# A change to a kernel

A Trainium2 kernel in raw Bass. Each change is traced through the code before it is run; then its result is given, and at the end why.

## The inputs

From the reference program:

~~~python
kernel_name = 'mk_conv_attn_hybrid_d4_conv_nchw512_r4_16571d'
~~~

The reference program's inputs, by name, type and shape:

~~~text
x: float32 [16, 128, 16, 16]
L0_conv_memory: float32 [256, 128]
L1_conv_w1: float32 [384, 128]
L1_conv_b1: float32 [384]
L1_conv_wa: float32 [128, 128]
L1_conv_ba: float32 [128]
L1_conv_wb: float32 [384, 128]
L1_conv_bb: float32 [384]
L1_conv_w2: float32 [128, 128]
L1_conv_b2: float32 [128]
L2_attn_wq: float32 [128, 128]
L2_attn_wk: float32 [128, 128]
L2_attn_wv: float32 [128, 128]
L2_attn_wo: float32 [128, 16]
L2_ffn_gate_w: float32 [16, 128]
L2_ffn_wg: float32 [16, 512, 128]
L2_ffn_wu: float32 [16, 512, 128]
L2_ffn_wd: float32 [16, 128, 512]
L2_ffn_swg: float32 [256, 128]
L2_ffn_swu: float32 [256, 128]
L2_ffn_swd: float32 [128, 256]
L3_attn_w_qkv: float32 [384, 128]
L3_attn_w_out: float32 [128, 128]
L3_ffn_W_router: float32 [128, 8]
L3_ffn_W1: float32 [8, 128, 512]
L3_ffn_b1: float32 [8, 512]
L3_ffn_W2: float32 [8, 512, 128]
L3_ffn_b2: float32 [8, 128]
~~~

## The kernel

This version passes the check below. Parts that the changes do not touch are left out, as marked.

~~~python
from contextlib import ExitStack
import concourse.bass as bass
from concourse import mybir
import numpy as np
F32 = mybir.dt.float32
BF16 = mybir.dt.bfloat16
I32 = mybir.dt.int32
U32 = mybir.dt.uint32
ALU = mybir.AluOpType
ACT = mybir.ActivationFunctionType
AX = mybir.AxisListType
P = 128
C = 128
B, HH, WW = 16, 16, 16
T = HH * WW
NT = B * T // P
MEM = 256
NH, HD = 8, 16
BH = B * NH
class Space:
    def __init__(self, nc, ctx, spent):
        self.nc, self.ctx, self.spent = nc, ctx, spent
        self.sems = []
        ctx.callback(self.give_back)
    def sb(self, name, shape, dt=F32):
        return self.ctx.enter_context(self.nc.sbuf_tensor(name, shape, dt))
    def ps(self, name, shape, dt=F32):
        return self.ctx.enter_context(self.nc.psum_tensor(name, shape, dt))
    def sem(self, name):
        self.sems.append(self.nc.alloc_semaphore(name))
        return self.sems[-1]
    def give_back(self):
        self.spent += self.sems
# ... lines 34 to 77 left out
        def _(sp):
            sp.dma_start(mem_rows[:], memory.rearrange("(m p) c -> p m c", p=P)).then_inc(mem_in, 16)
            for i in range(4):
                sp.dma_start(keep.xc[:, 4 * i:4 * i + 4, :],
                             x[4 * i:4 * i + 4].rearrange("b c h w -> c b (h w)")).then_inc(x_in[i], 16)
        @block.gpsimd
        def _(pool):
            pool.memset(keep.ident[:], 0.0).then_inc(const_ready, 1)
            pool.memset(keep.group4[:], 0.25).then_inc(const_ready, 1)
            pool.memset(keep.ones[:], 1.0).then_inc(const_ready, 1)
            pool.wait_ge(const_ready, 3)
            pool.affine_select(out=keep.ident[:], in_=keep.ident[:], compare_op=ALU.not_equal, fill=1.0,
                               base=0, pattern=[[-1, P]], channel_multiplier=1).then_inc(const_ready, 1)
            v = keep.group4[:].rearrange("p (g k) -> p g k", k=4)
            pool.affine_select(out=v, in_=v, compare_op=ALU.is_ge, fill=0.0,
                               base=0, pattern=[[-4, 32], [0, 4]], channel_multiplier=1).then_inc(const_ready, 1)
            pool.wait_ge(const_ready, 5)
            pool.affine_select(out=v, in_=v, compare_op=ALU.is_ge, fill=0.0,
                               base=3, pattern=[[4, 32], [0, 4]], channel_multiplier=-1).then_inc(const_ready, 1)
        @block.scalar
        def _(act):
            act.wait_ge(mem_len, 2)
            act.activation(mem_norm[:, 2:4], mem_norm[:, 0:2], ACT.Sqrt).then_inc(mem_len, 1)
            norm_scalar(act, g)
        @block.vector
        def _(dve):
            dve.wait_ge(mem_in, 16)
            for m in range(2):
                dve.tensor_tensor_reduce(mem_sq[:, m, :], mem_rows[:, m, :], mem_rows[:, m, :], 1.0, 0.0,
                                         ALU.mult, ALU.add, mem_norm[:, m:m + 1]).then_inc(mem_len, 1)
            dve.wait_ge(mem_len, 3)
            dve.tensor_scalar(mem_norm[:, 0:2], mem_norm[:, 2:4], 1e-12, None, ALU.max).then_inc(mem_len, 1)
            dve.wait_ge(mem_len, 4)
            dve.reciprocal(mem_norm[:, 2:4], mem_norm[:, 0:2]).then_inc(mem_len, 1)
            dve.wait_ge(mem_len, 5)
            for m in range(2):
                dve.tensor_scalar(mem_rows[:, m, :], mem_rows[:, m, :], mem_norm[:, 2 + m:3 + m], None,
                                  ALU.mult).then_inc(mem_step, 1)
            for i in range(4):
                dve.wait_ge(x_in[i], 16)
                with dve.Fori(4 * i, 4 * i + 4) as b:
                    dve.bn_stats(keep.bn[:, b, :], keep.xc[:, b, :]).then_inc(bn_done, 1)
            dve.wait_ge(mem_turned, 1)
            dve.tensor_copy(keep.mem_t[:], ps_mem[:, 0:MEM]).then_inc(mem_step, 1)
            dve.wait_ge(bn_done, B)
            norm_vector(dve, g, keep)
        @block.tensor
        def _(pe):
            pe.wait_ge(const_ready, 6)
            pe.wait_ge(mem_step, 2)
            for m in range(2):
                last = pe.transpose(ps_mem[:, m * P:(m + 1) * P], mem_rows[:, m, :], keep.ident[:])
            last.then_inc(mem_turned, 1)
            norm_tensor(pe, g, keep)
class norm_space:
    def __init__(self, nc, s, name):
        self.mv = s.sb(name + "_mv", [P, B, 2])
        self.both = s.sb(name + "_both", [P, 2, B])
        self.sq = s.sb(name + "_sq", [P, B])
        self.group = s.sb(name + "_group", [P, 2, B])
        self.gvar = s.sb(name + "_gvar", [P, B])
        self.gstd = s.sb(name + "_gstd", [P, B])
        self.ps = s.ps(name + "_ps", [P, 512])
        self.aggregated = s.sem(name + "_aggregated")
        self.channel = s.sem(name + "_channel")
        self.summed = s.sem(name + "_summed")
        self.step = s.sem(name + "_step")
        self.rstd = s.sem(name + "_rstd")
# ... lines 146 to 205 left out
        def _(act):
            def norm(b, u, early):
                if not early:
                    act.wait_ge(similar, b - 1)
                act.activation(xn[:, u].rearrange("p a b -> p (a b)"), keep.xc[:, b, :], ACT.Identity,
                               bias=keep.shift[:, bass.ds(b, 1)], scale=keep.rstd[:, bass.ds(b, 1)]).then_inc(normed, 1)
            def square(b, u, early):
                act.wait_ge(normed, b + 1)
                if not early:
                    act.wait_ge(similar, b - 1)
                act.activation(sq[:, u], xn[:, u], ACT.Square).then_inc(squared, 1)
            def length_out(b, u, early):
                act.wait_ge(similar, b + 1)
                if not early:
                    act.wait_ge(least_ready, b - 1)
                act.activation(length[:, u, :], ps_len[u][:, 0:2], ACT.Sqrt).then_inc(len_ready, 1)
            lagged(act, B, 2, [(3, length_out), (1, square), (0, norm)])
            norm_scalar(act, g)
        @block.tensor
        def _(pe):
            def compare(b, u, early):
                pe.wait_ge(squared, b + 1)
                if not early:
                    pe.wait_ge(indexed, 2 * (b - 1))
                    pe.wait_ge(len_ready, b - 1)
                for h in range(2):
                    pe.matmul(ps_sim[u][:, h, :], xn[:, u, h, :], keep.mem_t[:], start=True, stop=True)
                for h in range(2):
                    last = pe.matmul(ps_len[u][:, h:h + 1], sq[:, u, h, :], keep.ones[:, 0:1], start=True, stop=True)
                last.then_inc(similar, 1)
            def turn(b, u, early):
                pe.wait_ge(masked, 2 * b + 2)
                if not early:
                    pe.wait_ge(added, b - 1)
                for h in range(2):
                    last = pe.transpose(ps_row[u][:, h * P:(h + 1) * P], rowm[:, u, h, :], keep.ident[:])
                last.then_inc(turned, 1)
            lagged(pe, B, 2, [(7, turn), (2, compare)])
            norm_tensor(pe, g, keep)
        @block.gpsimd
        def _(pool):
            def gather(b, u, early):
                pool.wait_ge(indexed, 2 * b + 2)
                if not early:
                    pool.wait_ge(masked, 2 * (b - 1))
                pool.sem_inc(keep.waited)
                for h in range(2):
                    pool.indirect_dma_start(row[:, u, h, :], None, memory,
                                            bass.IndirectOffsetOnAxis(where[:, u, h, 0:1], 0)).then_inc(gathered[2 * u + h], 16)
            pool.memset(zero[:], 0.0).then_inc(zeroed, 1)
            lagged(pool, B, 2, [(4, gather)])
        @block.sync
        def _(sp):
            rows = xs_dram.rearrange("(a p b) c -> a p (b c)", p=P, b=8)
            sp.wait_ge(zeroed, 1)
            for i in range(rows.shape[0]):
                sp.dma_start(rows[i], zero[:]).then_inc(slots_stored, 16)
            sp.wait_ge(slots_stored, 16 * rows.shape[0])
# ... lines 264 to 310 left out
    def __init__(self, keep):
        self.bn, self.rstd, self.shift = keep.bn, keep.rstd2, keep.shift2
SHIFTS = [(0, 1), (2, 1), (1, 0), (1, 2), (1, 1)]
DOWN, UP, RIGHT, LEFT, STAY = range(5)
BRANCH_SHIFT = [[DOWN, UP, RIGHT, LEFT], [RIGHT, LEFT, DOWN, UP], [STAY] * 4]
GATE_OF_SHIFT = [0, 0, 1, 1, 2]
Q = 32
# ... lines 318 to 360 left out
        def _(sp):
            for dst, src in ((w1t[:], w1_t), (wat[:], wa_t), (wbt[:], wb_t), (keep.w2t[:], w2_t),
                             (b1s[:], b1), (bas[:], ba),
                             (bbs[:], bb), (b2s[:], b2)):
                sp.dma_start(dst, src).then_inc(w_in, 16)
            sp.wait_ge(zeroed, 1)
            for k in range(2):
                for q in range(4):
                    sp.dma_start(keep.w1s[Q * q:Q * q + Q, BRANCH_SHIFT[k][q], :],
                                 w1_rows[k * C + Q * q:k * C + Q * q + Q, :]).then_inc(rows_in, 16)
            sp.dma_start(keep.w1s[:, STAY, :], w1_rows[2 * C:3 * C, :]).then_inc(rows_in, 16)
            sp.wait_ge(rows_in, 16 * 9)
        @block.gpsimd
        def _(pool):
            pool.memset(keep.w1s[:], 0.0).then_inc(zeroed, 1)
        @block.scalar
        def _(act):
            with act.Fori(0, B) as b:
                act.activation(pad[:, b, 1:17, 1:17], keep.xc[:, b, :].rearrange("p (h w) -> p h w", w=WW),
                               ACT.Identity, bias=keep.shift2[:, bass.ds(b, 1)],
                               scale=keep.rstd2[:, bass.ds(b, 1)]).then_inc(padded, 1)
            act.wait_ge(hid_ps, 1)
            act.activation(hidden[:], ps_hid[:, 0:B], ACT.Gelu, bias=bas[:, 0:1]).then_inc(hid_sb, 1)
            act.wait_ge(soft, 6)
            act.activation(gate[:], hat[:], ACT.Exp).then_inc(exped, 1)
# ... lines 386 to 437 left out
        def _(pe):
            pe.wait_ge(w_in, 16 * 8)
            pe.wait_ge(summed, 11)
            for q in range(4):
                for k in range(3):
                    last = pe.matmul(ps_pool[Q * q:Q * q + Q, 0:B], w1t[:, k * C + Q * q:k * C + Q * q + Q],
                                     sums[:, BRANCH_SHIFT[k][q], :], start=(k == 0), stop=(k == 2))
            last.then_inc(pool_ps, 1)
            pe.wait_ge(pool_sb, 3)
            pe.matmul(ps_hid[:, 0:B], wat[:], pooled[:], start=True, stop=True).then_inc(hid_ps, 1)
            pe.wait_ge(hid_sb, 1)
            for k in range(3):
                last = pe.matmul(ps_hat[:, k * B:(k + 1) * B], wbt[:, k * C:(k + 1) * C], hidden[:], start=True, stop=True)
            last.then_inc(hat_ps, 1)
            pe.wait_ge(soft, 18)
            pe.matmul(ps_bias[:, 0:B], keep.w2t[:], mixed[:], start=True, stop=True).then_inc(bias_ps, 1)
def shifted_convolution(nc, top, keep):
    with ExitStack() as ctx:
# ... lines 456 to 467 left out
        turned = s.sem("cv_turned")
        stored = s.sem("cv_stored")
        counted = s.sem("cv_counted")
        block = ctx.enter_context(nc.Block())
        @block.vector
        def _(dve):
            def gate(b, u, early):
                if not early:
                    dve.wait_ge(joined, b - 1)
                for k in range(3):
                    dve.tensor_scalar(w2g[:, u, k, :], keep.w2t[:], keep.gate[:, k, bass.ds(b, 1)], None,
                                      ALU.mult).then_inc(gated, 1)
            def add(b, u, early):
                dve.wait_ge(shifted, b + 1)
                if not early:
                    dve.wait_ge(turned, b - 1)
                dve.scalar_tensor_tensor(xnew[:, u].rearrange("p a b -> p (a b)"), ps_z[u][:, 0:T],
                                         keep.zbias[:, bass.ds(b, 1)], keep.xc[:, b, :], ALU.add, ALU.add).then_inc(added, 1)
            def count(b, u, early):
                dve.wait_ge(stored, b + 1)
                for h in range(2):
                    dve.bn_stats(keep.tbn[:, 2 * b + h, :], keep.t[:, 2 * b + h, :]).then_inc(counted, 1)
            lagged(dve, B, 2, [(7, count), (4, add), (0, gate)])
        @block.scalar
        def _(act):
            def copy(b, u, early):
                act.wait_ge(joined, b + 1)
                if not early:
                    act.wait_ge(shifted, b - 1)
                act.activation(both[:, u, 0:4, :], ps_both[u][:, 0, :].rearrange("p (a b) -> p a b", b=C), ACT.Copy).then_inc(copied, 1)
                act.activation(both[:, u, 4, :], ps_both[u][:, 1, 0:C], ACT.Copy).then_inc(copied, 1)
            def store(b, u, early):
                act.wait_ge(turned, b + 1)
                act.activation(keep.t[:, bass.ds(2 * b, 2), :], ps_t[u][:, 0:T].rearrange("p (a b) -> p a b", b=C),
                               ACT.Copy).then_inc(stored, 1)
            lagged(act, B, 2, [(6, store), (2, copy)])
        @block.tensor
        def _(pe):
# ... lines 506 to 521 left out
            def turn(b, u, early):
                pe.wait_ge(added, b + 1)
                if not early:
                    pe.wait_ge(stored, b - 1)
                for h in range(2):
                    last = pe.transpose(ps_t[u][:, h * P:(h + 1) * P], xnew[:, u, h, :], keep.ident[:])
                last.then_inc(turned, 1)
            lagged(pe, B, 2, [(5, turn), (3, shift), (1, join)])
class TokenNorm:
    def __init__(self, s, keep, name, first=0, end=NT, eps=1e-5):
        self.keep, self.first, self.end, self.eps = keep, first, end, eps
        self.mv = s.sb(name + "_mv", [P, end - first, 2])
        self.var = s.sb(name + "_var", [P, end - first])
        self.aggregated = s.sem(name + "_aggregated")
        self.varied = s.sem(name + "_varied")
        self.rooted = s.sem(name + "_rooted")
        self.inverted = s.sem(name + "_inverted")
        self.ready = s.sem(name + "_ready")
# ... lines 540 to 553 left out
def soft_projections(nc, top, wqkv, wo, q_dram, keep):
    NG = 3 * NH
# ... lines 556 to 594 left out
        def _(sp):
            sp.dma_start(w[:], wqkv).then_inc(w_in, 16)
            sp.dma_start(wos[:], wo).then_inc(w_in, 16)
            for i in range(4):
                sp.wait_ge(unpacked, 3 * NT // 4 * (i + 1))
                part = slice(i * B * T // 4, (i + 1) * B * T // 4)
                sp.dma_start(q_dram[:, part], q_t[:, part]).then_inc(q_out, 16)
            sp.wait_ge(q_out, 64)
# ... lines 603 to 684 left out
            def turn(j, u, early):
                pe.wait_ge(normed, j + 1)
                if not early:
                    pe.wait_ge(xt_ready, j - 1)
                pe.transpose(ps_x[u][:, 0:P], xn[:, u, :], keep.ident[:]).then_inc(turned, 1)
# ... lines 690 to 709 left out
QUARTER = 64
GROUP = 4
NGROUP = T // GROUP
PER_Q = QUARTER // GROUP
ZR = 3
QX = 3
PAIRS = B // 2
def rosa_attention(nc, top, q_dram, keep):
    with ExitStack() as ctx:
# ... lines 719 to 768 left out
        U = len(units)
# ... lines 770 to 772 left out
        def by_dve(n):
            return units[n][0] is None or units[n][0] < PER_Q
# ... lines 775 to 780 left out
        def units_at(g):
            return [n for n in range(U) if units[n][0] == g]
        def items_before(q):
            return sum(units[n][0] is None or units[n][0] < PER_Q * q for n, _ in items)
# ... lines 785 to 900 left out
                act.wait_ge(bias_ready, g + 1)
                for i in range(GROUP):
                    n = GROUP * g + i + 1
                    act.activation(z[:, g % ZR, i, 0:n], z[:, g % ZR, i, 0:n], ACT.Exp, bias=bias[:, g % 2, i:i + 1],
                                   scale=10.0).then_inc(exped, 1)
            for n in range(B):
                hold(n, 0)
            act.wait_ge(cleared, 3)
            for g in range(NGROUP):
                if g >= 2:
                    back(g - 2)
                for n in units_at(g):
                    for k in units[n][3]:
                        hold(n, k)
                exp(g)
            back(NGROUP - 2)
            back(NGROUP - 1)
        @block.vector
        def _(dve):
            def scan(r):
                g, i = divmod(r, GROUP)
                nk = chunks[g // PER_Q]
                if i == 0:
                    dve.wait_ge(row_turned, g + 1)
                if r == 0:
                    dve.wait_ge(cleared, 3)
                else:
                    dve.wait_ge(scanned, r)
                if r >= 2:
                    dve.wait_ge(peaked, r - 1)
                at = i * nk * P
                dve.scalar_tensor_tensor(y[:, r % 2, 1:r + 2], y[:, (r + 1) % 2, 0:r + 1], 1.0,
                                         ps_row[g % 2][:, at // 512, at % 512:at % 512 + r + 1],
                                         ALU.add, ALU.mult).then_inc(scanned, 1)
            def add_prior(r):
                g, i = divmod(r, GROUP)
                if i == 0 and g >= ZR:
                    dve.wait_ge(back_turned, back_no[g - ZR, chunks[(g - ZR) // PER_Q] - 1] + 1)
                if i == 0 and g >= 2:
                    dve.wait_ge(exped, GROUP * (g - 1))
                dve.wait_ge(prior_ready, r + 1)
                dve.wait_ge(scanned, r + 1)
                dve.tensor_tensor_reduce(z[:, g % ZR, i, 0:r + 1], y[:, r % 2, 1:r + 2], prior[:, r % 4, 0:r + 1],
                                         1.0, -3.0e38, ALU.add, ALU.max, peak[:, g % 2, i:i + 1]).then_inc(peaked, 1)
            def back(g):
                q = g // PER_Q
                for k in range(chunks[q]):
                    no = back_no[g, k]
                    if no % 2 == 1:
                        dve.wait_ge(back_turned, no + 1)
                        r = GROUP * g % QUARTER
                        dve.tensor_copy(held[place[q][k]][:, r:r + GROUP, :].rearrange("p a b -> p (a b)"),
                                        ps_back[1][:]).then_inc(back_dve, 1)
            def scale(q, m):
                n = PAIRS * q + m
                rows = slice(QUARTER * (q % 2), QUARTER * (q % 2) + QUARTER)
                sums = sum_buffer(q, m)[rows, 0:2 * NH * (HD + 1)].rearrange("p (i h d) -> p i h d", i=2, d=HD + 1)
                dve.wait_ge(summed, n + 1)
                dve.reciprocal(inv[rows, n % 2], sums[:, :, :, HD]).then_inc(inverted, 1)
                dve.wait_ge(inverted, n + 1)
                if n >= 2:
                    dve.wait_ge(added, n - 1)
                dve.tensor_tensor(o[rows, n % 2], sums[:, :, :, 0:HD],
                                  inv[rows, n % 2, :, :, None].to_broadcast([QUARTER, 2, NH, HD]), ALU.mult).then_inc(scaled, 1)
            def count(q, m):
                if q % 2 == 0:
                    return
                dve.wait_ge(added, PAIRS * q + m + 1)
                for b in (2 * m, 2 * m + 1):
                    j = 2 * b + q // 2
                    dve.bn_stats(keep.tbn[:, j, :], keep.t[:, j, :]).then_inc(counted, 1)
            for n in range(B):
                spread(dve, n, qx_dve)
            for n in units_at(0):
                spread(dve, n, qx_dve)
            for g in range(NGROUP):
                for i in range(GROUP):
                    scan(GROUP * g + i)
                    if g or i:
                        add_prior(GROUP * g + i - 1)
                    if i == 0 and g:
                        dve.wait_ge(peaked, GROUP * g)
                        dve.tensor_scalar(bias[:, (g - 1) % 2, :], peak[:, (g - 1) % 2, :], -10.0, None, ALU.mult).then_inc(bias_ready, 1)
                    if i == 1:
                        for q, m in (sums_at(g - 1) if g else []):
                            scale(q, m)
                if g >= 2:
                    back(g - 2)
                for q, m in (sums_at(g - 3) if g >= 3 else []):
                    count(q, m)
                for n in units_at(g + 1):
                    if by_dve(n):
                        spread(dve, n, qx_dve)
            add_prior(T - 1)
            dve.wait_ge(peaked, T)
            dve.tensor_scalar(bias[:, (NGROUP - 1) % 2, :], peak[:, (NGROUP - 1) % 2, :], -10.0, None, ALU.mult).then_inc(bias_ready, 1)
            back(NGROUP - 2)
            back(NGROUP - 1)
            for q, m in last_sums:
                scale(q, m)
                if m:
                    count(q, m - 1)
            count(3, PAIRS - 1)
        @block.sync
        def _(sp):
            for n in range(U):
                _, q, b, _ = units[n]
                if n >= 4:
                    wait_spread(sp, n - 4)
                at = T * b + QUARTER * q
                sp.dma_start(q_in[:, n % 4, :], q_dram[:, at:at + QUARTER]).then_inc(q_loaded[n % 4], 16)
        @block.gpsimd
        def _(pool):
            def position(r):
                if r >= 4:
                    pool.wait_ge(peaked, r - 3)
                pool.tensor_scalar(prior[:, r % 4, 0:r + 1], iota[:, 0:r + 1], 1.0 / (r + 1), None, ALU.mult).then_inc(prior_ready, 1)
            def add(q, m):
                n = PAIRS * q + m
                rows = slice(QUARTER * (q % 2), QUARTER * (q % 2) + QUARTER)
                pool.wait_ge(prior_ready, priors)
                pool.wait_ge(qx_pool, expanded)
                pool.wait_ge(scaled, n + 1)
                j = 4 * m + q // 2
                at = keep.t[rows, j:j + 3:2, :].rearrange("p i (h d) -> p i h d", d=HD)
                pool.tensor_tensor(at, at, o[rows, n % 2], ALU.add).then_inc(added, 1)
            pool.memset(z[:].rearrange("p a b c -> p (a b c)"), 0.0).then_inc(cleared, 1)
            pool.memset(y[:].rearrange("p a b -> p (a b)"), 0.0).then_inc(cleared, 1)
            pool.iota(iota_i, pattern=[[1, T]], base=0, channel_multiplier=0).then_inc(iota_ready, 1)
            pool.wait_ge(iota_ready, 1)
            pool.tensor_copy(iota[:], iota_i).then_inc(iota_ready, 1)
            pool.wait_ge(iota_ready, 2)
            pool.memset(bias[:].rearrange("p a b -> p (a b)"), 0.0).then_inc(cleared, 1)
            for r in range(GROUP):
                position(r)
            for g in range(NGROUP):
                if g + 1 < NGROUP:
                    for i in range(GROUP):
                        position(GROUP * (g + 1) + i)
                for n in units_at(g + 1):
                    if not by_dve(n):
                        spread(pool, n, qx_pool)
                priors = min(GROUP * (g + 2), T)
                expanded = sum(not by_dve(n) and units[n][0] <= g + 1 for n in range(U))
                for q, m in (sums_at(g - 1) if g else []):
                    add(q, m)
                    pool.wait_ge(added, PAIRS * q + m + 1)
            for q, m in last_sums:
                add(q, m)
                pool.wait_ge(added, PAIRS * q + m + 1)
TOPK = 2
LOT = 4
HID = 512
KC = HID // P
SLOTS = 80 * P
XR = 4
class Moe:
    def __init__(self, s, name, experts, swiglu):
        self.name, self.n, self.swiglu = name, experts, swiglu
        self.tiles = (B * T * TOPK // P + experts) // 2 * 2
        self.up = [s.sb(f"{name}_up{i}", [P, experts, HID]) for i in range(2 if swiglu else 1)]
        self.down = s.sb(f"{name}_down", [P, experts, KC, C])
        if not swiglu:
            self.b1 = s.sb(f"{name}_b1", [P, experts, KC])
            self.b2 = s.sb(f"{name}_b2", [P, experts, C])
        self.slot = s.sb(f"{name}_slot", [P, NT, TOPK], U32)
        self.weight = s.sb(f"{name}_weight", [P, TOPK, NT])
        self.of_tile = s.sb(f"{name}_of_tile", [P, self.tiles], I32)
        self.up_in = [s.sem(f"{name}_up_in{i}") for i in range(2)]
        self.down_in = s.sem(f"{name}_down_in")
def load_experts(sp, m, up, down, b1=None, b2=None):
    half = m.n // 2
    for lot in range(2):
        part = slice(lot * half, (lot + 1) * half)
        for dst, src in zip(m.up, up):
            sp.dma_start(dst[:, part], src[:, part]).then_inc(m.up_in[lot], 16)
        sp.dma_start(m.down[:, part], down[:, part]).then_inc(m.down_in, 16)
    if b1 is not None:
        sp.dma_start(m.b1[:], b1).then_inc(m.down_in, 16)
        sp.dma_start(m.b2[:], b2[None, :, :].to_broadcast([P, m.n, C])).then_inc(m.down_in, 16)
def route(nc, top, m, router, loads, xn, keep):
    E, N = m.n, NT * m.n
    name = m.name
    with ExitStack() as ctx:
        s = Space(nc, ctx, keep.spent)
        def sb(what, shape, dt=F32):
            return s.sb(f"{name}_{what}", shape, dt)
        def sem(what):
            return s.sem(f"{name}_{what}")
        w = sb("router", [P, E])
        xt = sb("xt", [P, 2, LOT, P])
        lg = sb("lg", [P, NT, E])
        low = sb("low", [P, NT, E])
        pick = [sb(f"pick{k}", [P, NT, E]) for k in range(TOPK)]
        both = sb("both", [P, NT, E])
        tmp = sb("tmp", [P, NT, E])
        run = [sb(f"run{i}", [P, E, NT]) for i in range(2)]
        own = sb("own", [P, E, NT])
        at = sb("at", [P, NT])
        inv = sb("inv", [P, NT])
        idx = sb("idx", [P, NT])
        slot_f = sb("slot_f", [P, NT, TOPK])
        order_i = sb("order_i", [P, E], I32)
        order = sb("order", [P, E])
        number_i = sb("number_i", [P, m.tiles], I32)
        number = sb("number", [P, m.tiles])
        before = sb("before", [P, P])
        count = sb("count", [P, E])
        whole_i = sb("whole_i", [P, E], I32)
        whole = sb("whole", [P, E])
        end = [sb(f"end{i}", [P, E]) for i in range(2)]
        first = sb("first", [P, E])
        passed = sb("passed", [P, m.tiles, E])
        of_f = sb("of_f", [P, m.tiles])
        norm_of = TokenNorm(s, keep, name + "_norm")
        ps_x = [s.ps(f"{name}_ps_x{i}", [P, 512]) for i in range(2)]
        ps_l = [s.ps(f"{name}_ps_l{i}", [P, 512]) for i in range(2)]
        ps_in = s.ps(f"{name}_ps_in", [P, 512])
        ps_all = s.ps(f"{name}_ps_all", [P, 512])
        w_in, const = sem("w_in"), sem("const")
        normed, turned, xt_ready, logits, lg_ready = (sem(x) for x in ("normed", "turned", "xt_ready", "logits", "lg_ready"))
        step, exped, ranked = sem("step"), sem("exped"), sem("ranked")
        block = ctx.enter_context(nc.Block())
        @block.sync
        def _(sp):
            sp.dma_start(w[:], router).then_inc(w_in, 16)
            loads(sp)
        @block.gpsimd
        def _(pool):
            pool.memset(before[:], 1.0).then_inc(const, 1)
            pool.iota(order_i[:], pattern=[[1, E]], base=-64, channel_multiplier=0).then_inc(const, 1)
            pool.iota(number_i[:], pattern=[[1, m.tiles]], base=0, channel_multiplier=0).then_inc(const, 1)
            pool.wait_ge(const, 3)
            pool.affine_select(out=before[:], in_=before[:], compare_op=ALU.is_gt, fill=0.0, base=0,
                               pattern=[[1, P]], channel_multiplier=-1).then_inc(const, 1)
            pool.tensor_copy(order[:], order_i[:]).then_inc(const, 1)
            pool.tensor_copy(number[:], number_i[:]).then_inc(const, 1)
        @block.scalar
        def _(act):
            def norm(j, u, early):
                act.activation(xn[:, j, :], keep.t[:, j, :], ACT.Identity, bias=keep.tshift[:, bass.ds(j, 1)],
                               scale=keep.tscale[:, bass.ds(j, 1)]).then_inc(normed, 1)
            norm_of.root(act)
            act.wait_ge(norm_of.ready, 1)
            in_turn(act, NT, 2, norm)
            act.wait_ge(step, 2)
            act.activation(lg[:], lg[:], ACT.Exp).then_inc(exped, 1)
        @block.tensor
        def _(pe):
            def turn(n):
                pe.wait_ge(normed, LOT * (n + 1))
                if n >= 2:
                    pe.wait_ge(xt_ready, n - 1)
                for i in range(LOT):
                    last = pe.transpose(ps_x[n % 2][:, i * P:(i + 1) * P], xn[:, LOT * n + i, :], keep.ident[:])
                last.then_inc(turned, 1)
            def project(n):
                pe.wait_ge(xt_ready, n + 1)
                if n >= 2:
                    pe.wait_ge(lg_ready, n - 1)
                for i in range(LOT):
                    last = pe.matmul(ps_l[n % 2][:, i * E:(i + 1) * E], xt[:, n % 2, i, :], w[:], start=True, stop=True)
                last.then_inc(logits, 1)
            pe.wait_ge(w_in, 16)
            for n in range(NT // LOT):
                turn(n)
                if n:
                    project(n - 1)
            project(NT // LOT - 1)
            pe.wait_ge(ranked, 1)
            pe.wait_ge(const, 6)
            pe.matmul(ps_in[:, 0:N], before[:], both[:].rearrange("p a b -> p (a b)"), start=True, stop=True).then_inc(ranked, 1)
            pe.matmul(ps_all[:, 0:N], keep.ones[:], both[:].rearrange("p a b -> p (a b)"), start=True, stop=True).then_inc(ranked, 1)
        @block.vector
        def _(dve):
            def x_out(n, u, early):
                dve.wait_ge(turned, n + 1)
                if not early:
                    dve.wait_ge(logits, n - 1)
                dve.tensor_copy(xt[:, u].rearrange("p a b -> p (a b)"), ps_x[u][:]).then_inc(xt_ready, 1)
            def logits_out(n, u, early):
                dve.wait_ge(logits, n + 1)
                dve.tensor_copy(lg[:, bass.ds(LOT * n, LOT), :],
                                ps_l[u][:, 0:LOT * E].rearrange("p (a b) -> p a b", b=E)).then_inc(lg_ready, 1)
            norm_of.collect(dve)
            norm_of.finish(dve)
            lagged(dve, NT // LOT, 2, [(0, x_out), (1, logits_out)])
            dve.wait_ge(lg_ready, NT // LOT)
            dve.wait_ge(const, 6)
            done = [0]
            def then(ins):
                ins.then_inc(step, 1)
                done[0] += 1
                dve.wait_ge(step, done[0])
            def over(v):
                return v[:, :, None].to_broadcast([P, NT, E])
            orders = order[:, None, :].to_broadcast([P, NT, E])
            then(dve.tensor_reduce(at[:], lg[:], AX.X, ALU.max))
            then(dve.tensor_tensor(lg[:], lg[:], over(at), ALU.subtract))
            dve.wait_ge(exped, 1)
            then(dve.tensor_reduce(at[:], lg[:], AX.X, ALU.add))
            then(dve.reciprocal(inv[:], at[:]))
            then(dve.tensor_tensor(lg[:], lg[:], over(inv), ALU.mult))
            for k in range(TOPK):
                then(dve.tensor_reduce(m.weight[:, k, :], lg[:], AX.X, ALU.max))
                then(dve.tensor_tensor(tmp[:], lg[:], over(m.weight[:, k, :]), ALU.is_equal))
                then(dve.tensor_tensor(low[:], tmp[:], orders, ALU.mult))
                then(dve.tensor_reduce(idx[:], low[:], AX.X, ALU.min))
                then(dve.tensor_tensor(pick[k][:], orders, over(idx), ALU.is_equal))
                if k == 0:
                    then(dve.scalar_tensor_tensor(lg[:], pick[0][:], -4.0, lg[:], ALU.mult, ALU.add))
# ... lines 1212 to 1238 left out
                                   own[:].rearrange("p e j -> p j e"), ALU.add))
            for k in range(TOPK):
                then(dve.tensor_tensor(tmp[:], both[:], pick[k][:], ALU.mult))
                then(dve.tensor_reduce(slot_f[:, :, k], tmp[:], AX.X, ALU.add))
            then(dve.tensor_copy(m.slot[:], slot_f[:]))
            then(dve.tensor_tensor(passed[:], number[:, :, None].to_broadcast([P, m.tiles, E]),
                                   ends[:, None, :].to_broadcast([P, m.tiles, E]), ALU.is_ge))
            then(dve.tensor_reduce(of_f[:], passed[:], AX.X, ALU.add))
            then(dve.tensor_scalar(of_f[:], of_f[:], float(E - 1), None, ALU.min))
            then(dve.tensor_copy(m.of_tile[:], of_f[:]))
def dispatch(nc, top, m, xs_dram, xn, shared, keep):
    with ExitStack() as ctx:
        s = Space(nc, ctx, keep.spent)
        sent = [s.sem(f"{m.name}_sent{i}") for i in range(4)]
        if shared is not None:
            up, down = shared
            H = up.shape[1] // 2
            HC = H // P
            ws = s.sb("sh_up", [P, 2 * H])
            wd = s.sb("sh_down", [P, HC, C])
            xs = s.sb("sh_xs", [P, 2, C])
            xt = s.sb("sh_xt", [P, 2, P])
            act_g = s.sb("sh_act", [P, 2, H])
            hid = s.sb("sh_hid", [P, 2, H])
            ht = s.sb("sh_ht", [P, 2, HC, P])
            ps_x = [s.ps(f"sh_ps_x{i}", [P, 512]) for i in range(2)]
            ps_u = [s.ps(f"sh_ps_u{i}", [P, 512]) for i in range(2)]
            ps_h = [s.ps(f"sh_ps_h{i}", [P, 512]) for i in range(2)]
            ps_y = [s.ps(f"sh_ps_y{i}", [P, 512]) for i in range(2)]
            w_in, staged, turned, xt_ready, upped, silued, multiplied, h_turned, ht_ready, downed, added = (
                s.sem("sh_" + x) for x in ("w_in", "staged", "turned", "xt_ready", "upped", "silued", "multiplied",
                                           "h_turned", "ht_ready", "downed", "added"))
        block = ctx.enter_context(nc.Block())
        @block.gpsimd
        def _(pool):
            for j in range(NT):
                for k in range(TOPK):
                    n = TOPK * j + k
                    pool.indirect_dma_start(xs_dram, bass.IndirectOffsetOnAxis(m.slot[:, j, k:k + 1], 0),
                                            xn[:, j, :], None).then_inc(sent[n % 4], 16)
            for i in range(4):
                pool.wait_ge(sent[i], 16 * NT * TOPK // 4)
        if shared is None:
            return
        @block.sync
        def _(sp):
            sp.dma_start(ws[:], up).then_inc(w_in, 16)
            sp.dma_start(wd[:], down).then_inc(w_in, 16)
        @block.scalar
        def _(act):
            def stage(j, u, early):
                if not early:
                    act.wait_ge(turned, j - 1)
                act.activation(xs[:, u, :], xn[:, j, :], ACT.Copy).then_inc(staged, 1)
            def silu(j, u, early):
                act.wait_ge(upped, j + 1)
                if not early:
                    act.wait_ge(multiplied, j - 1)
                act.activation(act_g[:, u, :], ps_u[u][:, 0:H], ACT.Silu).then_inc(silued, 1)
            def h_out(j, u, early):
                act.wait_ge(h_turned, j + 1)
                if not early:
                    act.wait_ge(downed, j - 1)
                act.activation(ht[:, u], ps_h[u][:, 0:H].rearrange("p (a b) -> p a b", b=P), ACT.Copy).then_inc(ht_ready, 1)
            lagged(act, NT, 2, [(0, stage), (4, silu), (6, h_out)])
        @block.vector
        def _(dve):
            def x_out(j, u, early):
                dve.wait_ge(turned, j + 1)
                if not early:
                    dve.wait_ge(upped, j - 1)
                dve.tensor_copy(xt[:, u, :], ps_x[u][:, 0:P]).then_inc(xt_ready, 1)
            def multiply(j, u, early):
                dve.wait_ge(silued, j + 1)
                if not early:
                    dve.wait_ge(h_turned, j - 1)
                dve.tensor_tensor(hid[:, u, :], act_g[:, u, :], ps_u[u][:, H:2 * H], ALU.mult).then_inc(multiplied, 1)
            def add(j, u, early):
                dve.wait_ge(downed, j + 1)
                dve.tensor_tensor(keep.t[:, j, :], keep.t[:, j, :], ps_y[u][:, 0:C], ALU.add).then_inc(added, 1)
            lagged(dve, NT, 2, [(2, x_out), (4, multiply), (8, add)])
        @block.tensor
        def _(pe):
            def turn(j, u, early):
                pe.wait_ge(staged, j + 1)
                if not early:
                    pe.wait_ge(xt_ready, j - 1)
                pe.transpose(ps_x[u][:, 0:P], xs[:, u, :], keep.ident[:]).then_inc(turned, 1)
            def up_(j, u, early):
                pe.wait_ge(xt_ready, j + 1)
                if not early:
                    pe.wait_ge(multiplied, j - 1)
                pe.matmul(ps_u[u][:, 0:2 * H], xt[:, u, :], ws[:], start=True, stop=True).then_inc(upped, 1)
            def turn_h(j, u, early):
                pe.wait_ge(multiplied, j + 1)
                if not early:
                    pe.wait_ge(ht_ready, j - 1)
                for k in range(HC):
                    last = pe.transpose(ps_h[u][:, k * P:(k + 1) * P], hid[:, u, k * P:(k + 1) * P], keep.ident[:])
                last.then_inc(h_turned, 1)
            def down_(j, u, early):
                pe.wait_ge(ht_ready, j + 1)
                if not early:
                    pe.wait_ge(added, j - 1)
                for k in range(HC):
                    last = pe.matmul(ps_y[u][:, 0:C], ht[:, u, k, :], wd[:, k, :], start=(k == 0), stop=(k == HC - 1))
                last.then_inc(downed, 1)
            pe.wait_ge(w_in, 32)
            lagged(pe, NT, 2, [(1, turn), (3, up_), (5, turn_h), (7, down_)])
def again(j, depth):
    return not isinstance(j, int) or j >= depth
def experts(nc, top, m, xs_dram, ys_dram, keep):
    name, M = m.name, m.tiles
    with ExitStack() as ctx:
        s = Space(nc, ctx, keep.spent)
        xin = s.sb(f"{name}_xin", [P, XR, C])
        xt = s.sb(f"{name}_ext", [P, 2, P])
        w_up = [s.sb(f"{name}_w_up{i}", [P, 2, HID]) for i in range(len(m.up))]
        act_g = s.sb(f"{name}_act", [P, 2, HID])
        ht = s.sb(f"{name}_ht", [P, 2, KC, P])
        yout = s.sb(f"{name}_yout", [P, XR, C])
        ps_x = [s.ps(f"{name}_eps_x{i}", [P, 512]) for i in range(2)]
        ps_y = [s.ps(f"{name}_eps_y{i}", [P, 512]) for i in range(2)]
        ps_up = [[s.ps(f"{name}_eps_up{k}_{i}", [P, 512]) for i in range(2)] for k in range(len(m.up))]
        loaded = [s.sem(f"{name}_loaded{i}") for i in range(XR)]
        stored = [s.sem(f"{name}_stored{i}") for i in range(XR)]
        placed = [s.sem(f"{name}_placed{i}") for i in range(len(m.up))]
        turned, xt_ready, upped, silued, ht_ready, downed, y_ready = (
            s.sem(f"{name}_e_" + x) for x in ("turned", "xt_ready", "upped", "silued", "ht_ready", "downed", "y_ready"))
        block = ctx.enter_context(nc.Block())
        ht_steps = 1 if m.swiglu else KC
        def expert(eng, j):
            return eng.value_load(m.of_tile[0:1, bass.ds(j, 1)], min_val=0, max_val=m.n - 1)
        def weights_in(eng):
            for lot in range(2):
                eng.wait_ge(m.up_in[lot], 16 * len(m.up))
            eng.wait_ge(m.down_in, 16 * (2 if m.swiglu else 4))
        @block.sync
        def _(sp):
            def load(j, u, early):
                if not early:
                    sp.wait_ge(turned, j - XR + 1)
                sp.dma_start(xin[:, u, :], xs_dram[bass.ds(j * P, P), :]).then_inc(loaded[u], 16)
            in_turn(sp, M, XR, load)
        @block.gpsimd
        def _(pool):
            def store(j, u, early):
                pool.wait_ge(y_ready, j + 1)
                pool.dma_start(ys_dram[bass.ds(j * P, P), :], yout[:, u, :]).then_inc(stored[u], 16)
            in_turn(pool, M, XR, store)
            for u in range(XR):
                pool.wait_ge(stored[u], 16 * M // XR)
        @block.tensor
        def _(pe):
            def turn(j, u, early):
                pe.wait_ge(loaded[u], 4 * (j - u) + 16)
                if again(j, 2):
                    pe.wait_ge(xt_ready, j - 1)
                pe.transpose(ps_x[u % 2][:, 0:P], xin[:, u, :], keep.ident[:]).then_inc(turned, 1)
            def up(j, u, early):
                pe.wait_ge(xt_ready, j + 1)
                for sem in placed:
                    pe.wait_ge(sem, j + 1)
                if again(j, 2):
                    pe.wait_ge(ht_ready, ht_steps * (j - 1))
                for ps, w in zip(ps_up, w_up):
                    for k in range(KC):
                        last = pe.matmul(ps[u % 2][:, k * P:(k + 1) * P], w[:, u % 2, k * P:(k + 1) * P], xt[:, u % 2, :],
                                         start=True, stop=True)
                last.then_inc(upped, 1)
            def down(j, u, early):
                e = expert(pe, j)
                pe.wait_ge(ht_ready, ht_steps * (j + 1))
                if again(j, 2):
                    pe.wait_ge(y_ready, j - 1)
                for k in range(KC):
                    last = pe.matmul(ps_y[u % 2][:, 0:C], ht[:, u % 2, k, :], m.down[:, e, k, :], start=(k == 0), stop=(k == KC - 1))
                last.then_inc(downed, 1)
            weights_in(pe)
            lagged(pe, M, XR, [(0, turn), (2, up), (4, down)])
        @block.scalar
        def _(act):
            def place(j, u, early):
                e = expert(act, j)
                if again(j, 2):
                    act.wait_ge(upped, j - 1)
                act.activation(w_up[0][:, u % 2, :], m.up[0][:, e, :], ACT.Copy).then_inc(placed[0], 1)
            def silu(j, u, early):
                act.wait_ge(upped, j + 1)
                if again(j, 2):
                    act.wait_ge(ht_ready, j - 1)
                act.activation(act_g[:, u % 2, :], ps_up[0][u % 2][:], ACT.Silu).then_inc(silued, 1)
            weights_in(act)
            lagged(act, M, XR, ([(3, silu)] if m.swiglu else []) + [(1, place)])
        @block.vector
        def _(dve):
            def x_out(j, u, early):
                dve.wait_ge(turned, j + 1)
                if again(j, 2):
                    dve.wait_ge(upped, j - 1)
                dve.tensor_copy(xt[:, u % 2, :], ps_x[u % 2][:, 0:P]).then_inc(xt_ready, 1)
            def place(j, u, early):
                e = expert(dve, j)
                if again(j, 2):
                    dve.wait_ge(upped, j - 1)
                dve.tensor_copy(w_up[1][:, u % 2, :], m.up[1][:, e, :]).then_inc(placed[1], 1)
            def hidden(j, u, early):
                if not m.swiglu:
                    e = expert(dve, j)
                dve.wait_ge(silued if m.swiglu else upped, j + 1)
                if again(j, 2):
                    dve.wait_ge(downed, j - 1)
                if m.swiglu:
                    dve.tensor_tensor(ht[:, u % 2].rearrange("p a b -> p (a b)"), act_g[:, u % 2, :], ps_up[1][u % 2][:],
                                      ALU.mult).then_inc(ht_ready, 1)
                else:
                    for k in range(KC):
                        dve.tensor_scalar(ht[:, u % 2, k, :], ps_up[0][u % 2][:, k * P:(k + 1) * P],
                                          m.b1[:, bass.ds(e, 1), k], 0.0, ALU.add, ALU.max).then_inc(ht_ready, 1)
            def y_out(j, u, early):
                if not m.swiglu:
                    e = expert(dve, j)
                dve.wait_ge(downed, j + 1)
                if again(j, XR):
                    dve.wait_ge(stored[u], 4 * (j - u))
                if m.swiglu:
                    dve.tensor_copy(yout[:, u, :], ps_y[u % 2][:, 0:C]).then_inc(y_ready, 1)
                else:
                    dve.tensor_tensor(yout[:, u, :], ps_y[u % 2][:, 0:C], m.b2[:, e, :], ALU.add).then_inc(y_ready, 1)
            weights_in(dve)
            lagged(dve, M, XR, [(5, y_out), (1, x_out)] + ([(1, place)] if m.swiglu else []) + [(3, hidden)])
def fetch(pool, m, ys_dram, y, j, u, fetched):
    for k in range(TOPK):
        pool.indirect_dma_start(y[:, u, k, :], None, ys_dram[0:m.tiles * P, :],
                                bass.IndirectOffsetOnAxis(m.slot[:, j, k:k + 1], 0)).then_inc(fetched[u][k], 16)
def combine(nc, top, m, ys_dram, keep, tiles=NT, out=None):
    name = m.name
    with ExitStack() as ctx:
        s = Space(nc, ctx, keep.spent)
        y = s.sb(f"{name}_y", [P, 4, TOPK, C])
        fetched = [[s.sem(f"{name}_fetched{u}_{k}") for k in range(TOPK)] for u in range(4)]
        added = s.sem(f"{name}_added")
        counted = s.sem(f"{name}_counted")
        if out is not None:
            image = s.sb("out_image", [P, 4, T])
            ps_t = [s.ps(f"out_ps{i}", [P, 512]) for i in range(4)]
            turned = s.sem("out_turned")
            copied = s.sem("out_copied")
            stored = [s.sem(f"out_stored{i}") for i in range(4)]
        block = ctx.enter_context(nc.Block())
        @block.gpsimd
        def _(pool):
            for j in range(tiles):
                if j >= 4:
                    pool.wait_ge(added, TOPK * (j - 3))
                fetch(pool, m, ys_dram, y, j, j % 4, fetched)
        @block.vector
        def _(dve):
            def tile(j, u, early):
                for k in range(TOPK):
                    dve.wait_ge(fetched[u][k], 4 * (j - u) + 16)
                    if k or not isinstance(j, int) or j:
                        dve.wait_ge(added, TOPK * j + k)
                    dve.scalar_tensor_tensor(keep.t[:, j, :], y[:, u, k, :], m.weight[:, k, bass.ds(j, 1)],
                                             keep.t[:, j, :], ALU.mult, ALU.add).then_inc(added, 1)
                if out is None:
                    dve.wait_ge(added, TOPK * (j + 1))
                    dve.bn_stats(keep.tbn[:, j, :], keep.t[:, j, :]).then_inc(counted, 1)
            in_turn(dve, tiles, 4, tile)
        if out is None:
            return
        @block.tensor
        def _(pe):
            for b in range(B):
                pe.wait_ge(added, TOPK * 2 * (b + 1))
                if b >= 4:
                    pe.wait_ge(copied, b - 3)
                for h in range(2):
                    last = pe.transpose(ps_t[b % 4][:, h * P:(h + 1) * P], keep.t[:, 2 * b + h, :], keep.ident[:])
                last.then_inc(turned, 1)
        @block.scalar
        def _(act):
            def copy(b, u, early):
                act.wait_ge(turned, b + 1)
                if not early:
                    act.wait_ge(stored[u], 4 * (b - u))
                act.activation(image[:, u, :], ps_t[u][:, 0:T], ACT.Copy).then_inc(copied, 1)
            in_turn(act, B, 4, copy)
        @block.sync
        def _(sp):
            def store(b, u, early):
                sp.wait_ge(copied, b + 1)
                sp.dma_start(out[b].rearrange("c h w -> c (h w)"), image[:, u, :]).then_inc(stored[u], 16)
            in_turn(sp, B, 4, store)
            for u in range(4):
                sp.wait_ge(stored[u], 16 * B // 4)
UN = 6
def timetable(eng, parts):
    most = max(lag + (UN - 1 if each else 0) for lag, each, _ in parts)
    span = 2 * UN
    first = -(-(most + span) // span) * span
    def step(base, u, static):
        for lag, each, body in parts:
            ahead, i = divmod(u - lag, UN)
            if not each and i:
                continue
            if static:
                if 0 <= ahead < B:
                    body(ahead, i, ahead % 2, ahead < 2)
            else:
                body(base + ahead, i, ahead % 2, False)
    for n in range(first):
        step(0, n, True)
    with eng.Fori(first // span, B // 2) as k:
        for u in range(span):
            step(2 * k, u, False)
    for n in range(B * UN, B * UN + most + 1):
        step(0, n, True)
EARLY = 12
LATE = NT - EARLY
def causal_attention(nc, top, wqk, wv, wout, m, ys_dram, keep):
    with ExitStack() as ctx:
        s = Space(nc, ctx, keep.spent)
        wqk_s = s.sb("c_wqk", [P, 2 * C])
        wv_s = s.sb("c_wv", [P, C])
        wout_s = s.sb("c_wout", [P, C])
        ident_b = s.sb("c_ident_b", [P, P], BF16)
        mask = s.sb("c_mask", [P, 2, 512], BF16)
        xn = s.sb("c_xn", [P, 2, 2, C])
        xt = s.sb("c_xt", [P, 2, T])
        q = s.sb("c_q", [P, 2, T])
        k_ = s.sb("c_k", [P, 2, T])
        kx = s.sb("c_kx", [P, 2, NH, T])
        vx = s.sb("c_vx", [P, 2, 2, NH, HD + 1])
        peak = s.sb("c_peak", [P, 2, 4])
        e = s.sb("c_e", [P, 3, 512])
        pt = s.sb("c_pt", [P, 2, 512])
        inv = s.sb("c_inv", [P, 2, 2 * NH])
        on = s.sb("c_on", [P, 2, 2 * NH, HD])
        ot = s.sb("c_ot", [P, 2, 2, P])
        ps_x = s.ps("c_ps_x", [P, 512])
        ps_qk = s.ps("c_ps_qk", [P, 512])
        ps_v = s.ps("c_ps_v", [P, 512])
        ps_o = s.ps("c_ps_o", [P, 512])
        ps_s = [s.ps(f"c_ps_s{i}", [P, 512]) for i in range(2)]
        ps_t = [s.ps(f"c_ps_t{i}", [P, 512]) for i in range(2)]
        (w_in, const, normed, turned, xt_ready, qk_done, v_done, qk_out, v_out, kx_ready, scored, peaked, centred,
         exped, e_turned, back_act, back_dve, weighed, inverted, o_ready, o_turned, ot_ready, y_done, added) = (
            s.sem("c_" + x) for x in ("w_in", "const", "normed", "turned", "xt_ready", "qk_done", "v_done", "qk_out",
                                      "v_out", "kx_ready", "scored", "peaked", "centred", "exped", "e_turned",
                                      "back_act", "back_dve", "weighed", "inverted", "o_ready", "o_turned",
                                      "ot_ready", "y_done", "added"))
        counted = s.sem("c_counted")
        rows = s.sb("c_rows", [P, 4, TOPK, C])
        fetched = [[s.sem(f"c_fetched{u}_{k}") for k in range(TOPK)] for u in range(4)]
        taken = s.sem("c_taken")
        late_counted = s.sem("c_late_counted")
        early_norm = TokenNorm(s, keep, "norm3", 0, EARLY)
        late_norm = TokenNorm(s, keep, "norm3_late", EARLY, NT)
        block = ctx.enter_context(nc.Block())
        def unit(i):
            return (0, 4 * i, 4, P) if i < 2 else (1, 2 * (i - 2), 2, T)
        def least(b, n):
            return min(b + n, B) if isinstance(b, int) else b + n
        @block.sync
        def _(sp):
            for dst, src in ((wqk_s, wqk), (wv_s, wv), (wout_s, wout)):
                sp.dma_start(dst[:], src).then_inc(w_in, 16)
        @block.gpsimd
        def _(pool):
            pool.tensor_copy(ident_b[:], keep.ident[:]).then_inc(const, 1)
            pool.memset(mask[:].rearrange("p a b -> p (a b)"), 0.0).then_inc(const, 1)
            pool.memset(vx[:].rearrange("p a b c d -> p (a b c d)"), 1.0).then_inc(const, 1)
            pool.wait_ge(const, 3)
            pool.affine_select(out=mask[:, 0, :].rearrange("p (a b) -> p a b", b=P), in_=mask[:, 0, :].rearrange("p (a b) -> p a b", b=P),
                               compare_op=ALU.is_ge, fill=-1e30, base=0, pattern=[[0, 4], [-1, P]],
                               channel_multiplier=1).then_inc(const, 1)
            pool.affine_select(out=mask[:, 1, :].rearrange("p (a b) -> p a b", b=T), in_=mask[:, 1, :].rearrange("p (a b) -> p a b", b=T),
                               compare_op=ALU.is_ge, fill=-1e30, base=P, pattern=[[0, 2], [-1, T]],
                               channel_multiplier=1).then_inc(const, 1)
# ... lines 1619 to 1816 left out
def hybrid(nc, a, out):
    q_dram = nc.dram_tensor("q_scratch", [P, B * T], F32, kind="Internal").ap()
    xs_dram = nc.dram_tensor("xs_scratch", [SLOTS, C], F32, kind="Internal").ap()
    ys_dram = nc.dram_tensor("ys_scratch", [SLOTS, C], F32, kind="Internal").ap()
# ... lines 1821 to 1874 left out
def kernel(x, L0_conv_memory, L1_conv_w1, L1_conv_b1, L1_conv_wa, L1_conv_ba, L1_conv_wb, L1_conv_bb, L1_conv_w2,
# ... lines 1876 to 1903 left out
    given = {n: nc.dram_tensor("in_" + n, v.shape, mybir.dt.from_np(v.dtype), kind="ExternalInput").ap()
             for n, v in arrays.items()}
    out = nc.dram_tensor("out", [B, C, HH, WW], F32, kind="ExternalOutput").ap()
# ... lines 1907 to 1910 left out
~~~

## The check

Each version is built for the chip and then run in the instruction-level simulator with its race detector on. The run must end, and the outputs must be finite and agree with the reference within bounds. A version can fail by a data race, a semaphore race, a deadlock, NaN or inf, wrong values, a read of memory that it has not written, or a refusal by the build. The simulator fills memory that was never written with NaN and refuses most reads of bytes that still belong to an earlier tile.

## Change 1, to the kernel above

~~~diff
--- before.py
+++ after.py
@@ -1053,7 +1053,7 @@
 HID = 512
 KC = HID // P
 SLOTS = 80 * P
-XR = 4
+XR = 8
 class Moe:
     def __init__(self, s, name, experts, swiglu):
         self.name, self.n, self.swiglu = name, experts, swiglu
~~~

### Trace

1. The diff has one hunk: `XR = 4` becomes `XR = 8`. In `experts` it touches `xin` and `yout` (`[P, XR, C]`), the lists `loaded` and `stored` (one semaphore per slot), the trip width `u` of `in_turn` and `lagged`, the wait `turned, j - XR + 1`, the test `again(j, XR)`, and the closing `16 * M // XR`. The waits with a literal 4, `4 * (j - u) + 16` and `4 * (j - u)`, are not altered.

2. Space. `xin` goes from 4*128*4 = 2048 to 4096 bytes per partition, and `yout` likewise, so 4 KiB more in all. The total cannot be formed because many allocations are left out. PSUM is unchanged: `ps_x`, `ps_y` and `ps_up` are still lists of two, indexed with `u % 2`. With `m.swiglu` that is 2 + 2 + 4 = 8 banks, as before. The two lists add 8 semaphores per expert layer; the Trainium skill gives 256 per NeuronCore, and `reuse_semaphores` is left out, so the live count is not settled here.

3. Does `u % 2` still select the same halves? With eight slots, `j - u` is a multiple of 8, so `u % 2` equals `j % 2`. The guards written `again(j, 2)` on `upped`, `ht_ready`, `downed` and `y_ready` remain matched to two-deep buffers. This closes for `xt`, `w_up`, `act_g`, `ht` and the PSUM pairs.

4. Is `xin` overwritten early? `load` waits on `turned, j - XR + 1`. For j = 8 that is `turned` >= 1, meaning tile 0 has been transposed out of slot 0; for j = 9 it is 2; for j = 16 it is 9. Each load follows the reader of its slot, so the new depth holds here. The body of `in_turn` is left out, yet its arguments `M, XR, load` and the `early` flag fit this reading.

5. How far does `loaded[u]` rise? The only increment is `.then_inc(loaded[u], 16)`, one per load into slot u. The Trainium skill's DMA page says that 16 is the full completion count of one DMA. After tile j, `loaded[u]` is 16 * ((j - u) / XR + 1). With XR = 4 that equals 4*(j - u) + 16, which explains the literal. With XR = 8 it is 2*(j - u) + 16.

6. Run `turn`, which says `pe.wait_ge(loaded[u], 4 * (j - u) + 16)`. First trip, j = 0 to 7: j - u = 0, the wait is 16, and one load per slot meets it. `turned` can reach 8. Second trip, j = 8, u = 0: the wait is 4*8 + 16 = 48. Loads 0 and 8 bring `loaded[0]` to 32. The third load into slot 0 is j = 16.

7. Can load 16 arrive to supply the missing 16? It waits for `turned` >= 16 - 8 + 1 = 9. The ninth increment of `turned` comes from the transpose of tile 8, which stands behind the wait for 48. Load 15 needs `turned` >= 8 and may complete; it only adds to `loaded[7]`. Thus SP waits for PE at 9 and PE waits for SP at 48. No other printed line increments either semaphore.

8. Is tile 8 reached at all? `self.tiles` is (16*256*2/128 + experts)//2*2 = (64 + experts)//2*2, at least 64 for any expert count. A middle trip, such as j = 32, would ask 144 where 80 is the count, and the last would be further off. The loop cannot end before j = 8.

9. `y_out` has the same mismatch: `stored[u]` must reach `4 * (j - u)`, 32 at j = 8, when only one store of slot 0 has added 16. The next store of that slot is tile 8 itself. That is a second, independent stall, but PE's wait is earlier in the tile's path.

10. Could wrong data come first? Tiles 0 to 7 use first-trip waits of 16, which mean the whole DMA landed. The closing `16 * M // XR` is never reached. The oversized waits demand more than is needed, so they add no missing order before the stall.

11. The certain fault is the cycle between `load` at `turned` >= 9 and `turn` at `loaded[0]` >= 48, met in the first expert layer on every schedule. A refusal over space or semaphores is possible only through lines left out, with small growth. The forecast is a deadlock, stopping at tile 8 of the first `experts` call.

Verdict before the run: it deadlocks (chance of passing: 2 in 100).

### Result

The version deadlocked.

~~~text
DeadlockException: Deadlock detected!
simulate(): machine quiescent with 6 timeline(s) still parked — deadlock:
  Core 0: PE waits for SP, SP waits for PE.
  The program has branches, so an instruction said to be still to come may never run.
  Core 0: PE is stuck at I-10319 (EventSemaphore, just before kernel.py:1397): m2_loaded0 (Sem134) is 32 and must be >= 48. SP I-9867 (DMACopy, kernel.py:1381) adds 16 on each pass of its loop, and SP is stuck in that loop at I-19942.
  Core 0: SP is stuck at I-19942 (FusedRegOps, just before kernel.py:1381): m2_e_turned (Sem152) is 8 and must be >= 9. PE I-10320 (Matmult, kernel.py:1397) would add 1, but comes 1 instruction after I-10319, where PE is stuck; 15 more instructions would add to it.
  Core 0: PL is stuck at I-9963 (DMACopy, kernel.py:1387): m2_e_y_ready (Sem158) is 4 and must be >= 5. DVE I-12155 (TensorCopy, kernel.py:1465) would add 1, but DVE is stuck at it; 19 more instructions would add to it.
  Core 0: ACT is stuck at I-11583 (EventSemaphore, just before kernel.py:1430): m2_e_upped (Sem154) is 6 and must be >= 7. PE I-10332 (Matmult, kernel.py:1406) would add 1, but comes 11 instructions after I-10319, where PE is stuck; 17 more instructions would add to it.
  Core 0: DVE is stuck at I-12155 (TensorCopy, kernel.py:1465): m2_e_downed (Sem157) is 4 and must be >= 5. PE I-10371 (Matmult, kernel.py:1415) would add 1, but comes 23 instructions after I-10319, where PE is stuck; 19 more instructions would add to it.
~~~

## Trying a fix

Steps 6 and 7 found it: "m2_loaded0" is 32 and must be 48, "m2_e_turned" is 8 and must be 9. Step 9's slip in `y_out` also needs mending. Both factors must become `16 // XR`, one completion per trip over the ring.

~~~diff
--- before.py
+++ after.py
@@ -1392,5 +1392,5 @@
         def _(pe):
             def turn(j, u, early):
-                pe.wait_ge(loaded[u], 4 * (j - u) + 16)
+                pe.wait_ge(loaded[u], 16 // XR * (j - u) + 16)
                 if again(j, 2):
                     pe.wait_ge(xt_ready, j - 1)
@@ -1461,5 +1461,5 @@
                 dve.wait_ge(downed, j + 1)
                 if again(j, XR):
-                    dve.wait_ge(stored[u], 4 * (j - u))
+                    dve.wait_ge(stored[u], 16 // XR * (j - u))
                 if m.swiglu:
                     dve.tensor_copy(yout[:, u, :], ps_y[u % 2][:, 0:C]).then_inc(y_ready, 1)
~~~

At tile 8, `turn` now asks for 32 and `y_out` for 16, exactly what the finished DMAs of slot 0 give; later trips add 16 each. The eight-slot rings stay in use. What remains at risk is a tile count that is no multiple of 8, through `16 * M // XR` and the left-out `in_turn` and `lagged`. `SLOTS = 80 * P` suggests 72 or 80 tiles, which divide. The build already accepted the larger buffers. Chance of passing: 88 in 100.

The patched version passed the check.

The run confirms both thresholds together; no run tested the `y_out` hunk alone, and the patched version was not run on a chip. The patch cures the fault and gives up neither the depth of eight nor an overlap. The forecast's "72 or 80 tiles" was a guess at left-out expert counts. The closing `16 * M // XR` would still need mending for a tile count that is no multiple of 8.

## Why change 1 failed

The rule: a wait on a slot's semaphore must count the DMAs whose completion it needs, and none that can be issued only after the wait. Here each trip over the ring issues one DMA per slot and adds 16, so the factor on `j - u` is 16 divided by the ring's depth. Written `16 // XR`, it is exact only where the depth divides 16. It comes from the code's own increments and from the Trainium skill's DMA page, which gives 16 as a DMA's full completion count. Before the change, the depth of four made the literal 4 exact. A chip would hang on the same unsatisfiable wait.

The trace in hindsight. The forecast was right. Steps 6 and 7 decided it, and both hold. Step 4 rested on the left-out body of `in_turn`; SP parked in its load loop agrees with that reading. Step 2 left space and the semaphore total open; the program was built and simulated to the stall, and the patched version keeps the depth of eight, which settles both for this check. Step 9's second stall in `y_out` was not reached in the run; the patched version does not have it, since its wait became `16 // XR * (j - u)`.

To carry over. When a ring's depth changes, recompute every semaphore threshold derived from it, including literals such as 4 that stand for 16 divided by the depth, and test the first reuse of a slot by hand.
